# Second layer-norm bookkeeping of the output-projection stage, and ordering and group boundaries of the first-FFN activation pipeline

A Trainium2 kernel in raw Bass for eight cores, reviewed for correctness before it was run.

## The reference

~~~python
import numpy as np
import jax
import jax.numpy as jnp
def _softmax(x, axis=-1):
    return jax.nn.softmax(x, axis=axis)
def _gelu(x):
    return jax.nn.gelu(x, approximate=True)
def _silu(x):
    return jax.nn.silu(x)
def _sigmoid(x):
    return jax.nn.sigmoid(x)
def _layernorm(x, axis=-1, eps=1e-5):
    m = jnp.mean(x, axis=axis, keepdims=True)
    v = jnp.var(x, axis=axis, keepdims=True)
    return (x - m) / jnp.sqrt(v + eps)
def _scatter_add(tgt, idx, src, axis=0):
    return tgt.at[idx].add(src)
def _segment_sum(src, seg, n):
    return jax.ops.segment_sum(src, seg, n)
kernel_name = 'mk_sandwich_d1_jaxref_1024_cb2dc1'
def setup_inputs(seed: int = 0):
    np.random.seed(seed)
    _w = jnp.asarray
    def _L0_attn_setup():
        import jax, jax.numpy as jnp
        import numpy as np
        import math
        H = 16
        HD = 64
        def get_slopes(n):
            def pow2(n):
                start = 2 ** (-2 ** (-(math.log2(n) - 3)))
                return [start * start ** i for i in range(n)]
            if math.log2(n).is_integer():
                return pow2(n)
            c = 2 ** math.floor(math.log2(n))
            return pow2(c) + get_slopes(2 * c)[0::2][:n - c]
        key = jax.random.key(seed)
        ks = jax.random.split(key, 6)
        b, n, d = (2, 2048, 1024)
        s = 1.0 / math.sqrt(d)
        return {'x': jax.random.normal(ks[0], (b, n, d), jnp.float32), 'Wq': jax.random.normal(ks[1], (d, d), jnp.float32) * s, 'Wk': jax.random.normal(ks[2], (d, d), jnp.float32) * s, 'Wv': jax.random.normal(ks[3], (d, d), jnp.float32) * s, 'Wo': jax.random.normal(ks[4], (d, d), jnp.float32) * s, 'bo': jnp.zeros((d,), jnp.float32)}
    _L0_attn_in = _L0_attn_setup()
    def _L0_ffn_setup():
        import jax, jax.numpy as jnp
        import numpy as np
        MANT_BITS = 8
        _PWL_X = jnp.linspace(-4.0, 4.0, 33, dtype=jnp.float32)
        _PWL_Y = 0.5 * _PWL_X * (1.0 + jax.lax.erf(_PWL_X / jnp.sqrt(jnp.float32(2.0))))
        def float2fix(x, mantissa_bits):
            s = jnp.float32(2.0 ** mantissa_bits)
            q = jnp.round(x * s) / s
            return x + jax.lax.stop_gradient(q - x)
        def pwlin_gelu_basic(x, mantissa_bits_in, mantissa_bits_out):
            xq = float2fix(x, mantissa_bits_in)
            y = jnp.interp(xq, _PWL_X, _PWL_Y)
            y = jnp.where(xq > 4.0, xq, jnp.where(xq < -4.0, jnp.float32(0.0), y))
            return float2fix(y, mantissa_bits_out)
        key = jax.random.key(seed)
        k_x, k_w1, k_b1, k_w2, k_b2 = jax.random.split(key, 5)
        dim, ff_dim = (1024, 4096)
        B, S = (32, 512)
        sc1 = 1.0 / np.sqrt(dim)
        sc2 = 1.0 / np.sqrt(ff_dim)
        return {'x': jax.random.normal(k_x, (B, S, dim), dtype=jnp.float32), 'w1': jax.random.uniform(k_w1, (dim, ff_dim), jnp.float32, -sc1, sc1), 'b1': jax.random.uniform(k_b1, (ff_dim,), jnp.float32, -sc1, sc1), 'w2': jax.random.uniform(k_w2, (ff_dim, dim), jnp.float32, -sc2, sc2), 'b2': jax.random.uniform(k_b2, (dim,), jnp.float32, -sc2, sc2)}
    _L0_ffn_in = _L0_ffn_setup()
    _d = {
        "L0_attn_x": _L0_attn_in["x"],
        "L0_attn_Wq": _L0_attn_in["Wq"],
        "L0_attn_Wk": _L0_attn_in["Wk"],
        "L0_attn_Wv": _L0_attn_in["Wv"],
        "L0_attn_Wo": _L0_attn_in["Wo"],
        "L0_attn_bo": _L0_attn_in["bo"],
        "L0_ffn_w1": _L0_ffn_in["w1"],
        "L0_ffn_b1": _L0_ffn_in["b1"],
        "L0_ffn_w2": _L0_ffn_in["w2"],
        "L0_ffn_b2": _L0_ffn_in["b2"],
    }
    _x0 = _d["L0_attn_x"]
    _d["L0_attn_x"] = jax.random.normal(jax.random.fold_in(jax.random.key(seed), 1), (4, 4096, 1024), dtype=_x0.dtype)
    del _x0
    return _d
def reference(L0_attn_x, L0_attn_Wq, L0_attn_Wk, L0_attn_Wv, L0_attn_Wo, L0_attn_bo, L0_ffn_w1, L0_ffn_b1, L0_ffn_w2, L0_ffn_b2):
    def _L0_attn_ref(x, Wq, Wk, Wv, Wo, bo):
        import jax, jax.numpy as jnp
        import numpy as np
        import math
        H = 16
        HD = 64
        def get_slopes(n):
            def pow2(n):
                start = 2 ** (-2 ** (-(math.log2(n) - 3)))
                return [start * start ** i for i in range(n)]
            if math.log2(n).is_integer():
                return pow2(n)
            c = 2 ** math.floor(math.log2(n))
            return pow2(c) + get_slopes(2 * c)[0::2][:n - c]
        b, n, d = x.shape
        def heads(w):
            return (x @ w).reshape(b, n, H, HD).transpose(0, 2, 1, 3)
        q, k, v = (heads(Wq), heads(Wk), heads(Wv))
        scores = jnp.einsum('bhqd,bhkd->bhqk', q, k)
        pos = jnp.arange(n)
        dist = jnp.abs(pos[None, :] - pos[:, None]).astype(scores.dtype)
        slopes = jnp.asarray(get_slopes(H), dtype=scores.dtype)
        scores = scores - slopes[:, None, None] * dist
        causal = pos[None, :] > pos[:, None]
        scores = jnp.where(causal, -jnp.inf, scores)
        attn = jax.nn.softmax(scores / math.sqrt(HD), axis=-1)
        ctx = jnp.einsum('bhqk,bhkd->bhqd', attn, v)
        ctx = ctx.transpose(0, 2, 1, 3).reshape(b, n, d)
        return ctx @ Wo + bo
    def _L0_ffn_ref(x, w1, b1, w2, b2):
        import jax, jax.numpy as jnp
        import numpy as np
        MANT_BITS = 8
        _PWL_X = jnp.linspace(-4.0, 4.0, 33, dtype=jnp.float32)
        _PWL_Y = 0.5 * _PWL_X * (1.0 + jax.lax.erf(_PWL_X / jnp.sqrt(jnp.float32(2.0))))
        def float2fix(x, mantissa_bits):
            s = jnp.float32(2.0 ** mantissa_bits)
            q = jnp.round(x * s) / s
            return x + jax.lax.stop_gradient(q - x)
        def pwlin_gelu_basic(x, mantissa_bits_in, mantissa_bits_out):
            xq = float2fix(x, mantissa_bits_in)
            y = jnp.interp(xq, _PWL_X, _PWL_Y)
            y = jnp.where(xq > 4.0, xq, jnp.where(xq < -4.0, jnp.float32(0.0), y))
            return float2fix(y, mantissa_bits_out)
        h = jnp.einsum('bsd,df->bsf', x, w1) + b1
        h = float2fix(h, MANT_BITS)
        h = pwlin_gelu_basic(h, MANT_BITS, MANT_BITS)
        h = float2fix(h, MANT_BITS)
        out = jnp.einsum('bsf,fd->bsd', h, w2) + b2
        return float2fix(out, MANT_BITS)
    x = L0_attn_x
    x = x + _layernorm(_L0_attn_ref(_layernorm(x, axis=-1), L0_attn_Wq, L0_attn_Wk, L0_attn_Wv, L0_attn_Wo, L0_attn_bo), axis=-1)
    x = x + _layernorm(_L0_ffn_ref(_layernorm(x, axis=-1), L0_ffn_w1, L0_ffn_b1, L0_ffn_w2, L0_ffn_b2), axis=-1)
    return x
~~~

## The kernel before

This version failed with a data race:

~~~text
RaceCondition: Single-core race (core 0)
READ(cr0_142) without proper synchronization with prior op WRITE(cr0_142) which is DVE instruction #963, but this READ is only synchronized with DVE instructions through #962.
Prior Instruction I-13677 : DVE TensorScalarPtr out=[dt.int32@cr0_142_set:[[512, 128], [1, 512]]] in=[dt.int32@cu0_136_set:[[512, 128], [1, 512]], 63] op0=AluOpType.bitwise_and reverse0=False op1=AluOpType.bypass reverse1=False apply_transpose=False is_tensor_scalar_addr=False is_scalar_tensor_tensor=False is_tensor_tensor_scan=False negate_second_output=False  update:S[sem_v]++1
Current Instruction I-13678 : DVE TensorScalarPtr wait:S[sem_g]>=209 out=[dt.float32@g1_0_148_set:[[512, 128], [1, 512]]] in=[dt.int32@cr0_142_set:[[512, 128], [1, 512]], 4, dt.float32@g1_0_148_set:[[512, 128], [1, 512]]] op0=AluOpType.mult reverse0=False op1=AluOpType.mult reverse1=False apply_transpose=False is_tensor_scalar_addr=False is_scalar_tensor_tensor=True is_tensor_tensor_scan=False negate_second_output=False  update:S[sem_v]++1
~~~

~~~python
import contextlib
import itertools
import numpy as np
import ml_dtypes
import concourse.bass as bass
import concourse.mybir as mybir
from concourse.bass_utils import run_bass_kernel_spmd
F32 = mybir.dt.float32
BF16 = mybir.dt.bfloat16
I32 = mybir.dt.int32
AF = mybir.ActivationFunctionType
ALU = mybir.AluOpType
B, N, D = 4, 4096, 1024
H = 16
FF = 4096
NP = 16
MYN = NP * 128
NG = 4
HP = H // 2
SLOPES = [2.0 ** (-0.5 * (i + 1)) for i in range(H)]
MSHIFT = 12.0
RMAGIC = 12582912.0
SB0 = 16512
def build_nc():
    nc = bass.Bass("TRN2", target_bir_lowering=False)
    ap = lambda nm, shp, ty, kind: nc.dram_tensor(nm, shp, ty, kind=kind).ap()
    x_d = ap("x_full", [N, D], F32, "ExternalInput")
    wqkv_d = ap("wqkv", [3, HP, 128, 1024], F32, "ExternalInput")
    wo_d = ap("wo", [128, 8 * 1024], F32, "ExternalInput")
    w1_d = ap("w1", [32 * 128, 1024], F32, "ExternalInput")
    w2_d = ap("w2", [FF, D], F32, "ExternalInput")
    b1_d = ap("b1", [128, 32], F32, "ExternalInput")
    bo_d = ap("bo", [1, D], F32, "ExternalInput")
    b2_d = ap("b2", [1, D], F32, "ExternalInput")
    ident_d = ap("identc", [128, 128], BF16, "ExternalInput")
    mask_d = ap("maskc", [128, 256], BF16, "ExternalInput")
    bias_d = ap("biasc", [128, H * 16], F32, "ExternalInput")
    cfac_d = ap("cfacc", [128, H], F32, "ExternalInput")
    zcol_d = ap("zcolc", [128, H * 2], BF16, "ExternalInput")
    sel_d = ap("selc", [128, 3], F32, "ExternalInput")
    out_d = ap("out", [MYN, D], F32, "ExternalOutput")
    x2_d = ap("x2scr", [MYN, D], F32, "Internal")
    w1b_d = ap("w1bf", [32 * 128, 1024], BF16, "Internal")
    ENG = ("sync", "tensor", "vector", "scalar", "gpsimd")
    ops = {e: [] for e in ENG}
    seen = {e: {} for e in ENG}
    own = {"tensor": "t", "vector": "v", "scalar": "s", "gpsimd": "g"}
    cnt = {s: 0 for s in own.values()}
    semh = {}
    def put(eng, fn, after=(), inc=False):
        need = {}
        for tok in after:
            if tok is not None and tok[1] > max(seen[eng].get(tok[0], 0), need.get(tok[0], 0)):
                need[tok[0]] = tok[1]
        seen[eng].update(need)
        todo = list(need.items())
        for s, v in todo[:-1]:
            ops[eng].append(lambda io, s=s, v=v: io.wait_ge(semh[s], v))
        last = todo[-1] if todo else None
        tok = None
        if inc:
            cnt[own[eng]] += 1
            tok = (own[eng], cnt[own[eng]])
        def run(io, last=last, fn=fn, tok=tok):
            i = fn(io)
            if last:
                i.wait_op(semh[last[0]], last[1], "sem-ge")
            if tok:
                i.then_inc(semh[tok[0]], 1)
        ops[eng].append(run)
        return tok
    def dma(eng, out, in_, sem, after=()):
        need = {}
        for tok in after:
            if tok is not None and tok[1] > max(seen[eng].get(tok[0], 0), need.get(tok[0], 0)):
                need[tok[0]] = tok[1]
        seen[eng].update(need)
        for s, v in need.items():
            ops[eng].append(lambda io, s=s, v=v: io.wait_ge(semh[s], v))
        cnt[sem] = cnt.get(sem, 0) + 16
        ops[eng].append(lambda io: io.dma_start(out=out, in_=in_).then_inc(semh[sem], 16))
        return (sem, cnt[sem])
    addr = {"at": SB0}
    def sb(nm, cols, ty, at=None):
        size = cols * (2 if ty == BF16 else 4)
        if at is None:
            at = addr["at"]
            addr["at"] = (at + size + 31) // 32 * 32
        return nc.alloc_sbuf_tensor_at(nm, [128, cols], ty, offset=at)
    ident = sb("ident", 128, BF16)
    mask = sb("mask", 256, BF16)
    biasT = sb("biasT", H * 16, F32)
    cfac = sb("cfac", H, F32)
    zcol = sb("zcol", H * 2, BF16)
    sel = sb("sel", 3, F32)
    b1s = sb("b1s", 32, F32)
    borow = sb("borow", D, BF16)
    b2row = sb("b2row", D, BF16)
    ones = sb("ones", 128, BF16)
    nhalf = sb("nhalf", 1, F32)
    q25 = sb("q25", 1, F32)
    NS = 4
    bst = [sb(f"bst{i}", 12, F32) for i in range(NS)]
    mv = [sb(f"mv{i}", 2, F32) for i in range(NS)]
    rs = [sb(f"rs{i}", 3, F32) for i in range(NS)]
    nm = [sb(f"nm{i}", 1, F32) for i in range(NS)]
    zt = [sb(f"zt{i}", 4, F32) for i in range(2)]
    rz = [sb(f"rz{i}", 4, F32) for i in range(2)]
    R0 = addr["at"]
    R1 = R0 + 32 * 1024
    R2 = R1 + 64 * 1024
    R3 = R2 + 16 * 1024
    K = 1024
    ctx = sb("ctx", NP * D, BF16, R0)
    xlT = sb("xlT", 8 * N, BF16, R1)
    xst = [sb(f"xst{i}", D, F32, R2 + i * 4 * K) for i in range(3)]
    xl = [sb(f"xl{i}", D, BF16, R2 + (12 + 2 * i) * K) for i in range(2)]
    K2 = [[sb(f"K2_{b}{h}", MYN, BF16, R3 + (b * 2 + h) * 4 * K) for h in range(2)] for b in range(2)]
    Q2 = [[sb(f"Q2_{b}{h}", MYN, BF16, R3 + (16 + (b * 2 + h) * 4) * K) for h in range(2)] for b in range(2)]
    VB = 32 * 2 * 66
    Vb = [sb(f"V{b}", VB, BF16, R3 + 32 * K + b * VB * 2) for b in range(2)]
    r = R3 + 32 * K + 2 * VB * 2
    Wb = [[sb(f"W{b}{k}", 1024, BF16, r + (b * 3 + k) * 2 * K) for k in range(3)] for b in range(2)]
    kst = [sb(f"kst{i}", 512, BF16, r + (12 + i) * K) for i in range(4)]
    P = [sb(f"P{i}", 1024, BF16, r + (16 + 2 * i) * K) for i in range(4)]
    end_b = r + 24 * K
    bt = [sb(f"bt{i}", D, F32, R3 + i * 4 * K) for i in range(3)]
    bh = [sb(f"bh{i}", D, BF16, R3 + (12 + 2 * i) * K) for i in range(3)]
    w2s = sb("w2s", 32 * 1024, BF16, R1)
    wos = sb("wos", 8 * 1024, BF16, R2)
    xl2T = sb("xl2T", 8 * MYN, BF16, R3)
    ctxT = [sb(f"ctxT{i}", 1024, BF16, R3 + (32 + 2 * i) * K) for i in range(2)]
    xin = [sb(f"xin{i}", D, F32, R3 + (36 + 4 * i) * K) for i in range(2)]
    x2 = [sb(f"x2_{i}", D, F32, R3 + (44 + 4 * i) * K) for i in range(2)]
    xl2 = [sb(f"xl2_{i}", D, BF16, R3 + (52 + 2 * i) * K) for i in range(2)]
    xm = [sb(f"xm{i}", D, F32, R3 + (56 + 4 * i) * K) for i in range(2)]
    hq = sb("hq", 32 * 512, BF16, R3 + 32 * K)
    x2in = [sb(f"x2in{i}", D, F32, R0 + 4 * i * K) for i in range(2)]
    osb = [sb(f"osb{i}", D, F32, R0 + (8 + 4 * i) * K) for i in range(2)]
    ot = [sb(f"ot{i}", D, F32, R0 + (16 + 4 * i) * K) for i in range(2)]
    w1s = [sb(f"w1s{i}", 1024, BF16, R0 + (24 + 2 * i) * K) for i in range(4)]
    CH0 = [R3 + 64 * K, R3 + 74 * K, R2]
    NC_ = 3
    cu = [sb(f"cu{i}", 512, I32, CH0[i]) for i in range(NC_)]
    cs = [sb(f"cs{i}", 512, I32, CH0[i] + 2 * K) for i in range(NC_)]
    cr = [sb(f"cr{i}", 512, I32, CH0[i] + 4 * K) for i in range(NC_)]
    g0 = [sb(f"g0_{i}", 512, F32, CH0[i] + 6 * K) for i in range(NC_)]
    g1 = [sb(f"g1_{i}", 512, F32, CH0[i] + 8 * K) for i in range(NC_)]
    assert max(end_b, R3 + 84 * K) <= 229368, max(end_b, R3 + 84 * K)
    stk = contextlib.ExitStack()
    e = stk.enter_context
    with stk:
        ps = lambda s, nm_, cols, ty: s.enter_context(nc.psum_tensor(nm_, [128, cols], ty))
        base = contextlib.ExitStack()
        pj = [ps(base, f"pj{i}", 512, F32) for i in range(2)]
        acc = [ps(base, f"acc{i}", 512, F32) for i in range(2)]
        st_a = contextlib.ExitStack()
        pT = [ps(st_a, f"pT{i}", 1024, BF16) for i in range(4)]
        st_a.close()
        st_b = contextlib.ExitStack()
        S = [ps(st_b, f"S{i}", 1024, F32) for i in range(2)]
        st_b.close()
        base.close()
        st_c = contextlib.ExitStack()
        pW = [ps(st_c, f"pW{i}", 1024, F32) for i in range(2)]
        pU = [ps(st_c, f"pU{i}", 1024, BF16) for i in range(2)]
        pF = [ps(st_c, f"pF{i}", 512, F32) for i in range(2)]
        st_c.close()
        t_c = None
        for dst, src in ((ident, ident_d), (mask, mask_d), (biasT, bias_d), (cfac, cfac_d),
                         (zcol, zcol_d), (sel, sel_d), (b1s, b1_d)):
            t_c = dma("sync", dst[:], src, "cl")
        for i in range(3):
            t_c = dma("sync", bt[0][i:i + 1, :], bo_d, "cl")
            t_c = dma("sync", bt[1][i:i + 1, :], b2_d, "cl")
        def load_w(hp, after=()):
            t = None
            for k in range(3):
                t = dma("gpsimd", Wb[hp % 2][k][:], wqkv_d[k, hp], f"w{hp % 2}", after)
            return t
        t_w = {0: load_w(0), 1: load_w(1)}
        put("vector", lambda io: io.memset(ones[:], 1.0))
        put("vector", lambda io: io.memset(nhalf[:], -0.5))
        put("vector", lambda io: io.memset(q25[:], 0.25))
        put("vector", lambda io: io.memset(borow[:], 0.0))
        put("vector", lambda io: io.memset(b2row[:], 0.0))
        for b in range(2):
            vv = Vb[b][:].rearrange("p (o t x c) -> p o t x c", o=2, t=NP, x=2)
            put("vector", lambda io, vv=vv: io.memset(vv[:, 0, :, :, 64:65], 1.0))
            t_vset = put("vector", lambda io, vv=vv: io.memset(vv[:, 0, :, :, 65:66], 0.0), inc=True)
        t_b1 = put("vector", lambda io: io.tensor_scalar(
            out=b1s[:], in0=b1s[:], scalar1=256.0, scalar2=None, op0=ALU.mult),
            after=[t_c, t_vset], inc=True)
        p3 = slice(0, 3)
        t_b1 = put("vector", lambda io: io.tensor_scalar(
            out=bt[1][p3, :], in0=bt[1][p3, :], scalar1=256.0, scalar2=None, op0=ALU.mult), inc=True)
        for src, dst in ((bt[0], borow), (bt[1], b2row)):
            t = put("vector", lambda io, s=src: io.tensor_copy(out=bh[0][p3, :], in_=s[p3, :]),
                    after=[t_b1], inc=True)
            t = put("vector", lambda io, s=src: io.tensor_tensor(
                out=s[p3, :], in0=s[p3, :], in1=bh[0][p3, :], op=ALU.subtract), after=[t], inc=True)
            t = put("vector", lambda io, s=src: io.tensor_copy(out=bh[1][p3, :], in_=s[p3, :]),
                    after=[t], inc=True)
            t = put("vector", lambda io, s=src: io.tensor_tensor(
                out=bt[2][p3, :], in0=s[p3, :], in1=bh[1][p3, :], op=ALU.subtract), after=[t], inc=True)
            t = put("vector", lambda io: io.tensor_scalar(
                out=bt[2][p3, :], in0=bt[2][p3, :], scalar1=sel[p3, 2:3], scalar2=None, op0=ALU.mult),
                after=[t], inc=True)
            t = put("vector", lambda io: io.scalar_tensor_tensor(
                out=bt[2][p3, :], in0=bh[1][p3, :], scalar=sel[p3, 1:2], in1=bt[2][p3, :],
                op0=ALU.mult, op1=ALU.add), after=[t], inc=True)
            t_b1 = put("vector", lambda io, d=dst: io.scalar_tensor_tensor(
                out=d[p3, :], in0=bh[0][p3, :], scalar=sel[p3, 0:1], in1=bt[2][p3, :],
                op0=ALU.mult, op1=ALU.add), after=[t], inc=True)
        t_brow = t_b1
        sn = {"i": 0}
        slot_free = [[] for _ in range(NS)]
        def stats(halves, after):
            k = sn["i"] % NS
            sn["i"] += 1
            a = list(after) + slot_free[k]
            put("vector", lambda io: io.bn_stats(out=bst[k][:, 0:6], in_=halves[0]), after=a)
            t = put("vector", lambda io: io.bn_stats(out=bst[k][:, 6:12], in_=halves[1]), inc=True)
            return k, t
        def stats2(k, t, neg=False, eps=1e-5):
            t = put("vector", lambda io: io.bn_aggr(
                out=mv[k][:], in_=bst[k][:].rearrange("p (a b) -> p a b", b=6)), after=[t], inc=True)
            t = put("gpsimd", lambda io: io.tensor_scalar(
                out=rs[k][:, 1:2], in0=mv[k][:, 1:2], scalar1=eps, scalar2=None, op0=ALU.add),
                after=[t], inc=True)
            t = put("gpsimd", lambda io: io.tensor_tensor(
                out=rs[k][:, 0:1], in0=rs[k][:, 1:2], in1=nhalf[:], op=ALU.pow),
                after=[t, t_vset], inc=True)
            if neg:
                t2 = put("gpsimd", lambda io: io.tensor_scalar(
                    out=rs[k][:, 2:3], in0=mv[k][:, 0:1], scalar1=-1.0, scalar2=None, op0=ALU.mult),
                    inc=True)
                t = put("gpsimd", lambda io: io.tensor_tensor(
                    out=nm[k][:], in0=rs[k][:, 2:3], in1=rs[k][:, 0:1], op=ALU.mult),
                    after=[t2], inc=True)
            return t
        xlT3 = xlT[:].rearrange("p (c n) -> p c n", c=8)
        t_xT = {}
        xfree, xlfree, pTfree = [None] * 3, [None] * 2, [None] * 4
        def ln_load(t):
            return dma("sync", xst[t % 3][:], x_d[t * 128:(t + 1) * 128, :], f"x{t % 3}",
                       [xfree[t % 3]])
        def ln_a(t, t_x):
            k, tk = stats((xst[t % 3][:, 0:512], xst[t % 3][:, 512:1024]), [t_x])
            return k, stats2(k, tk)
        def ln_b(t, k, t_r):
            tn = put("vector", lambda io: io.tensor_scalar(
                out=xl[t % 2][:], in0=xst[t % 3][:], scalar1=mv[k][:, 0:1], scalar2=rs[k][:, 0:1],
                op0=ALU.subtract, op1=ALU.mult), after=[t_r, xlfree[t % 2]], inc=True)
            xfree[t % 3] = tn
            slot_free[k] = [tn]
            tm = None
            for c in range(8):
                tm = put("tensor", lambda io, c=c: io.transpose(
                    pT[t % 4][:, c * 128:(c + 1) * 128], xl[t % 2][:, c * 128:(c + 1) * 128], ident[:]),
                    after=[tn, pTfree[t % 4], t_c] if c == 0 else (), inc=(c == 7))
            xlfree[t % 2] = tm
            col = (t % 2) * MYN + (t // 2) * 128
            te = put("scalar", lambda io: io.copy(
                out=xlT3[:, :, col:col + 128], in_=pT[t % 4][:].rearrange("p (c n) -> p c n", c=8)),
                after=[tm], inc=True)
            pTfree[t % 4] = te
            t_xT[t] = te
        pjn = {"i": 0}
        pjfree = [None, None]
        ksn = {"i": 0}
        kstfree = [None] * 4
        kq_t = {}
        v_t = {}
        att_end = {}
        def proj_units(hp, ev):
            pb = hp % 2
            gate = lambda: att_end.get(hp - 2)
            zv = Vb[pb][:].rearrange("p (o t x c) -> p o t x c", o=2, t=NP, x=2)
            def kq(kind, blk):
                b = pjn["i"] % 2
                pjn["i"] += 1
                s = ksn["i"] % 4
                ksn["i"] += 1
                w = 0 if kind == "q" else 1
                col = blk * 512 + (MYN if kind == "ko" else 0)
                t = None
                last = 2 * (blk * 4 + 3) + (1 if kind == "ko" else 0)
                for c in range(8):
                    t = put("tensor", lambda io, c=c: io.matmul(
                        pj[b][:], Wb[pb][w][:, c * 128:(c + 1) * 128], xlT3[:, c, col:col + 512],
                        start=(c == 0), stop=(c == 7)),
                        after=[pjfree[b], t_w[hp], t_xT[last]] if c == 0 else (), inc=(c == 7))
                    if c % 2 == 1 and c < 7:
                        yield
                if ev == "scalar":
                    t = put("scalar", lambda io: io.copy(out=kst[s][:], in_=pj[b][:]),
                            after=[t, kstfree[s]], inc=True)
                else:
                    t = put("vector", lambda io: io.tensor_copy(out=kst[s][:], in_=pj[b][:]),
                            after=[t, kstfree[s]], inc=True)
                pjfree[b] = t
                dst = Q2 if kind == "q" else K2
                rows = {"q": (0, 64), "k": (0,), "ko": (64,)}[kind]
                for hh in range(2):
                    for r0 in rows:
                        t2 = dma("sync", dst[pb][hh][r0:r0 + 64, blk * 512:(blk + 1) * 512],
                                 kst[s][hh * 64:hh * 64 + 64, :], f"k{s}", [t, gate(), t_brow])
                kstfree[s] = t2
                kq_t[hp, kind, blk] = t2
                yield
            def v(o, blk):
                b = pjn["i"] % 2
                pjn["i"] += 1
                t = None
                for i in range(4):
                    tl = blk * 4 + i
                    col = tl * 128 + (MYN if o else 0)
                    for c in range(8):
                        t = put("tensor", lambda io, c=c, i=i, col=col: io.matmul(
                            pj[b][:, i * 128:(i + 1) * 128], xlT3[:, c, col:col + 128],
                            Wb[pb][2][:, c * 128:(c + 1) * 128], start=(c == 0), stop=(c == 7)),
                            after=[pjfree[b], t_w[hp], t_xT[2 * (blk * 4 + 3) + o]] if c == 0 else (),
                            inc=(c == 7 and i == 3))
                    if i < 3:
                        yield
                dst = zv[:, o, blk * 4:blk * 4 + 4, :, 0:64]
                src = pj[b][:].rearrange("p (t x c) -> p t x c", t=4, x=2)
                if o:
                    for hh in range(2):
                        h = hp * 2 + hh
                        if ev == "scalar":
                            t2 = put("scalar", lambda io, hh=hh, h=h: io.activation(
                                out=dst[:, :, hh], in_=src[:, :, hh], func=AF.Copy,
                                scale=cfac[:, h:h + 1]), after=[t, gate()], inc=True)
                        else:
                            t2 = put("vector", lambda io, hh=hh, h=h: io.tensor_scalar(
                                out=dst[:, :, hh], in0=src[:, :, hh], scalar1=cfac[:, h:h + 1],
                                scalar2=None, op0=ALU.mult), after=[t, gate()], inc=True)
                elif ev == "scalar":
                    t2 = put("scalar", lambda io: io.copy(out=dst, in_=src), after=[t, gate()], inc=True)
                else:
                    t2 = put("vector", lambda io: io.tensor_copy(out=dst, in_=src),
                             after=[t, gate()], inc=True)
                pjfree[b] = t2
                v_t[hp, o, blk] = t2
                yield
            def zfill():
                t = None
                for hh in range(2):
                    h = hp * 2 + hh
                    t = put("gpsimd", lambda io, hh=hh, h=h: io.tensor_copy(
                        out=zv[:, 1, :, hh, 64:66],
                        in_=zcol[:, h * 2:h * 2 + 2].unsqueeze(1).broadcast_to([128, NP, 2])),
                        after=[t_c, gate()], inc=True)
                v_t[hp, "z"] = t
                yield
            us = []
            for blk in range(NG):
                us += [kq("k", blk), kq("ko", blk), kq("q", blk), v(0, blk), v(1, blk)]
            us.insert(3, zfill())
            return us
        Sfree = [None, None]
        Pfree = [None] * 4
        accfree = [None, None]
        zn = {"i": 0}
        steps = [(hp, hh, g, j) for hp in range(HP) for hh in range(2) for g in range(NG)
                 for j in range(4 * g + 4)]
        p_t = {}
        def qk_exp(i):
            hp, hh, g, j = steps[i]
            pb, h = hp % 2, hp * 2 + hh
            d = max(0, j - 4 * g)
            c0 = d * 128
            s, p = i % 2, i % 4
            t = None
            for o in range(2):
                r0 = o * 64
                t = put("tensor", lambda io, o=o, r0=r0: io.matmul(
                    S[s][:, o * 512 + c0:(o + 1) * 512],
                    K2[pb][hh][r0:r0 + 64, j * 128:(j + 1) * 128],
                    Q2[pb][hh][r0:r0 + 64, g * 512 + c0:(g + 1) * 512], start=True, stop=True),
                    after=[Sfree[s], kq_t[hp, "q", g], kq_t[hp, "ko", j // 4], kq_t[hp, "k", j // 4]]
                    if o == 0 else (), inc=(o == 1))
            col = h * 16 + j - 4 * g + 12
            P3 = P[p][:].rearrange("p (o c) -> p o c", o=2)
            t = put("scalar", lambda io: io.activation(
                out=P3[:, :, c0:512], in_=S[s][:].rearrange("p (o c) -> p o c", o=2)[:, :, c0:512],
                func=AF.Exp, bias=biasT[:, col:col + 1], scale=0.125), after=[t, Pfree[p]], inc=True)
            Sfree[s] = t
            if j >= 4 * g:
                t = put("vector", lambda io: io.tensor_tensor(
                    out=P3[:, :, c0:c0 + 128], in0=P3[:, :, c0:c0 + 128],
                    in1=mask[:].rearrange("p (o c) -> p o c", o=2), op=ALU.mult),
                    after=[t, t_c], inc=True)
            p_t[i] = t
        def av(i):
            hp, hh, g, j = steps[i]
            pb, h = hp % 2, hp * 2 + hh
            d = max(0, j - 4 * g)
            p = i % 4
            a = (h * NG + g) % 2
            zv = Vb[pb][:].rearrange("p (o t x c) -> p o t x c", o=2, t=NP, x=2)
            first = True
            t = None
            todo = [(o, q) for o in range(2) for q in range(d, 4)]
            for o, q in todo:
                lastmm = (o, q) == todo[-1]
                t = put("tensor", lambda io, o=o, q=q, st=(j == 0 and first), sp=(j == 4 * g + 3 and lastmm):
                        io.matmul(acc[a][:, q * 66:(q + 1) * 66],
                                  P[p][:, o * 512 + q * 128:o * 512 + (q + 1) * 128],
                                  zv[:, o, j, hh, :], start=st, stop=sp, skip_group_check=True),
                        after=[p_t[i], accfree[a], v_t[hp, 0, j // 4], v_t[hp, 1, j // 4], v_t[hp, "z"],
                               t_vset] if first else (), inc=lastmm)
                first = False
            Pfree[p] = t
            att_end[hp] = t
            if j < 4 * g + 3:
                return
            k = zn["i"] % 2
            zn["i"] += 1
            A3 = acc[a][:, 0:264].rearrange("p (q c) -> p q c", c=66)
            tz = put("vector", lambda io: io.tensor_copy(
                out=zt[k][:], in_=A3[:, :, 64]), after=[t], inc=True)
            tz = put("vector", lambda io: io.tensor_tensor(
                out=zt[k][:], in0=zt[k][:], in1=A3[:, :, 65], op=ALU.add), after=[tz], inc=True)
            tz = put("vector", lambda io: io.reciprocal(out=rz[k][:], in_=zt[k][:]), after=[tz], inc=True)
            c3 = ctx[:].rearrange("p (t c) -> p t c", t=NP)
            accfree[a] = put("vector", lambda io: io.tensor_tensor(
                out=c3[:, 4 * g:4 * g + 4, h * 64:(h + 1) * 64], in0=A3[:, :, 0:64],
                in1=rz[k][:].unsqueeze(2).broadcast_to([128, 4, 64]), op=ALU.mult),
                after=[tz], inc=True)
        units0 = proj_units(0, "scalar")
        ublk = [units0[0:6], units0[6:11], units0[11:16], units0[16:21]]
        pend = None
        t_load = {t: ln_load(t) for t in range(2)}
        for t in range(32):
            k, t_r = ln_a(t, t_load[t])
            if pend:
                ln_b(*pend)
            if t + 2 < 32:
                t_load[t + 2] = ln_load(t + 2)
            pend = (t, k, t_r)
            if t % 8 == 1 and t > 8:
                for u in ublk[t // 8 - 1]:
                    for _ in u:
                        pass
        ln_b(*pend)
        for u in ublk[3]:
            for _ in u:
                pass
        t_ev0 = pjfree[(pjn["i"] - 1) % 2]
        proj_end = ("t", cnt["t"])
        t_w1 = None
        for i in range(4):
            t_w1 = dma("gpsimd", w1b_d[i * 1024:(i + 1) * 1024, :], w1_d[i * 1024:(i + 1) * 1024, :], "w1c")
        t_wo = dma("gpsimd", wos[:], wo_d, "wo", [xfree[0], xfree[1], xfree[2], xlfree[0], xlfree[1]])
        Sfree = [t_ev0, t_ev0]
        per = len(steps) // HP
        cost = lambda i: 0.19 + 2 * (512 - 128 * max(0, steps[i][3] - 4 * steps[i][2])) * 0.00083
        tot = sum(cost(i) for i in range(per))
        gen, done, spent = iter(()), 0, 0.0
        for i in range(len(steps)):
            hp = steps[i][0]
            if i % per == 0:
                if hp + 2 < HP:
                    t_w[hp + 2] = load_w(hp + 2, [proj_end])
                if hp + 1 < HP:
                    gen = itertools.chain(*proj_units(hp + 1, "vector"))
                done, spent = 0, 0.0
            qk_exp(i)
            if i >= 2:
                av(i - 2)
            spent += cost(i)
            while hp + 1 < HP and done < 81 and done < 81 * spent / (0.95 * tot):
                next(gen, None)
                done += 1
            if i % per == per - 1 and hp + 1 < HP:
                for _ in gen:
                    pass
                proj_end = ("t", cnt["t"])
                if hp + 1 == HP - 1:
                    for f in range(0, 32, 4):
                        t_w2 = dma("gpsimd", w2s[:, f * 1024:(f + 4) * 1024].rearrange("p (f d) -> p f d", f=4),
                                   w2_d[f * 128:(f + 4) * 128, :].rearrange("(f p) d -> p f d", p=128),
                                   "w2", [proj_end])
        av(len(steps) - 2)
        av(len(steps) - 1)
        t_att = att_end[HP - 1]
        t_ctx = ("v", cnt["v"])
        ctx3 = ctx[:].rearrange("p (t c) -> p t c", t=NP)
        xl2T3 = xl2T[:].rearrange("p (c n) -> p c n", c=8)
        pUfree = [t_ctx, t_ctx]
        un = {"i": 0}
        pWfree = [t_ctx, t_ctx]
        ctxTfree, xinfree, xmfree, xl2free = ([t_ctx, t_ctx] for _ in range(4))
        x2free = [[t_ctx], [t_ctx]]
        C = {}
        t_x2s = {}
        t_x2T = {}
        def c_transpose(src, ready):
            u = un["i"] % 2
            un["i"] += 1
            tm = None
            for c in range(8):
                tm = put("tensor", lambda io, c=c: io.transpose(
                    pU[u][:, c * 128:(c + 1) * 128], src[:, c * 128:(c + 1) * 128], ident[:]),
                    after=list(ready) + [pUfree[u]] if c == 0 else (), inc=(c == 7))
            return u, tm
        def c_load(j):
            C[j, "x"] = dma("sync", xin[j % 2][:], x_d[2 * j * 128:(2 * j + 1) * 128, :], f"xi{j % 2}",
                            [xinfree[j % 2]])
        def c0(j):
            u, tm = c_transpose(ctx3[:, j, :], [t_ctx])
            te = put("scalar", lambda io: io.copy(out=ctxT[j % 2][:], in_=pU[u][:]),
                     after=[tm, ctxTfree[j % 2]], inc=True)
            pUfree[u] = te
            C[j, "ct"] = te
        def c1(j):
            b = j % 2
            t = None
            for c in range(8):
                for hf in range(2):
                    put("tensor", lambda io, c=c, hf=hf: io.matmul(
                        pW[b][:, hf * 512:(hf + 1) * 512], ctxT[b][:, c * 128:(c + 1) * 128],
                        wos[:, c * 1024 + hf * 512:c * 1024 + (hf + 1) * 512],
                        start=(c == 0), stop=False),
                        after=[C[j, "ct"], pWfree[b], t_wo] if c == 0 and hf == 0 else ())
            for hf in range(2):
                t = put("tensor", lambda io, hf=hf: io.matmul(
                    pW[b][:, hf * 512:(hf + 1) * 512], ones[:], borow[:, hf * 512:(hf + 1) * 512],
                    start=False, stop=True), after=[t_brow], inc=True)
            ctxTfree[b] = t
            k, tk = stats((pW[b][:, 0:512], pW[b][:, 512:1024]), [t])
            C[j, "k"] = k
            C[j, "r"] = stats2(k, tk, neg=True)
            C[j, "xm"] = put("scalar", lambda io: io.activation(
                out=xm[b][:], in_=xin[b][:], func=AF.Identity, bias=nm[k][:], scale=1.0),
                after=[C[j, "r"], C[j, "x"], xmfree[b]], inc=True)
            xinfree[b] = C[j, "xm"]
        def c2(j):
            b, k = j % 2, C[j, "k"]
            t = None
            for hf in range(2):
                sl = slice(hf * 512, (hf + 1) * 512)
                t = put("vector", lambda io, sl=sl: io.scalar_tensor_tensor(
                    out=x2[b][:, sl], in0=pW[b][:, sl], scalar=rs[k][:, 0:1], in1=xm[b][:, sl],
                    op0=ALU.mult, op1=ALU.add), after=[C[j, "xm"], C[j, "r"]] + x2free[b], inc=True)
            pWfree[b] = t
            xmfree[b] = t
            slot_free[k] = [t]
            t_x2s[j] = dma("sync", x2_d[j * 128:(j + 1) * 128, :], x2[b][:], f"xs{b}", [t])
            k, tk = stats((x2[b][:, 0:512], x2[b][:, 512:1024]), [t])
            C[j, "k2"] = k
            C[j, "r2"] = stats2(k, tk, neg=True)
        def c3(j):
            b, k = j % 2, C[j, "k2"]
            t = put("scalar", lambda io: io.activation(
                out=xl2[b][:], in_=x2[b][:], func=AF.Identity, bias=nm[k][:], scale=rs[k][:, 0:1]),
                after=[C[j, "r2"], xl2free[b]], inc=True)
            slot_free[k] = [t]
            C[j, "xl2"] = t
        def c4(j):
            b = j % 2
            u, tm = c_transpose(xl2[b], [C[j, "xl2"]])
            xl2free[b] = tm
            te = put("scalar", lambda io: io.copy(
                out=xl2T3[:, :, j * 128:(j + 1) * 128],
                in_=pU[u][:].rearrange("p (c n) -> p c n", c=8)), after=[tm], inc=True)
            pUfree[u] = te
            t_x2T[j] = te
        c_load(0)
        c_load(1)
        c0(0)
        for n in range(NP + 3):
            if n + 1 < NP:
                c0(n + 1)
            if n < NP:
                c1(n)
                if n + 2 < NP:
                    c_load(n + 2)
            if 0 <= n - 1 < NP:
                c2(n - 1)
                c3(n - 1)
                x2free[(n - 1) % 2] = [t_x2s[n - 1], C[n - 1, "xl2"]]
            if 0 <= n - 2 < NP:
                c4(n - 2)
        t_c1v, t_c1s, t_c1t = ("v", cnt["v"]), ("s", cnt["s"]), ("t", cnt["t"])
        hqv = hq[:].rearrange("p (a b t c) -> p a b t c", a=8, b=4, t=4)
        def slot_of(g, ft):
            if g % 2 == 0:
                return hqv[:, ft % 8, ft // 8]
            return hqv[:, ft % 8, :, ft // 8]
        w1free = [t_c1t] * 4
        pFfree = [t_c1v, t_c1v]
        ch_free = [[t_c1v, t_c1t] for _ in range(NC_)]
        t_hq = {}
        hq_free = {(-1, 0): [t_c1s, t_c1t, t_x2s[NP - 2], t_x2s[NP - 1]]}
        w1n = {"i": 0}
        t_w1l = {}
        order = [(g, ft) for g in range(NG) for ft in range(32)]
        def w1_load(n):
            s = n % 4
            ft = order[n][1]
            t_w1l[n] = dma("sync", w1s[s][:], w1b_d[ft * 128:(ft + 1) * 128, :], f"w1{s}",
                           [w1free[s], t_w1, t_c1v])
        F = {}
        def f_mm(n):
            g, ft = order[n]
            b = n % 2
            t = None
            for c in range(8):
                t = put("tensor", lambda io, c=c: io.matmul(
                    pF[b][:], w1s[n % 4][:, c * 128:(c + 1) * 128], xl2T3[:, c, g * 512:(g + 1) * 512],
                    start=(c == 0), stop=(c == 7)),
                    after=[t_w1l[n], pFfree[b], t_x2T[4 * g + 3]] if c == 0 else (), inc=(c == 7))
                if c % 4 == 3 and c < 7:
                    yield
            w1free[n % 4] = t
            if n + 4 < len(order):
                w1_load(n + 4)
            k = n % NC_
            t = put("scalar", lambda io: io.activation(
                out=cu[k][:], in_=pF[b][:], func=AF.Identity, bias=b1s[:, ft:ft + 1], scale=256.0),
                after=[t] + ch_free[k], inc=True)
            pFfree[b] = t
            F[n, "u"] = t
        def f_a(n):
            k = n % NC_
            t1 = put("vector", lambda io: io.tensor_scalar(
                out=cs[k][:], in0=cu[k][:], scalar1=-64, scalar2=None, op0=ALU.bitwise_and),
                after=[F[n, "u"]], inc=True)
            F[n, "r"] = put("vector", lambda io: io.tensor_scalar(
                out=cr[k][:], in0=cu[k][:], scalar1=63, scalar2=None, op0=ALU.bitwise_and), inc=True)
            t = put("scalar", lambda io: io.activation(
                out=g0[k][:], in_=cs[k][:], func=AF.Gelu, bias=0.0, scale=1.0 / 256), after=[t1], inc=True)
            t = put("scalar", lambda io: io.activation(
                out=g1[k][:], in_=cs[k][:], func=AF.Gelu, bias=q25[:], scale=1.0 / 256), inc=True)
            F[n, "d"] = put("gpsimd", lambda io: io.tensor_tensor(
                out=g1[k][:], in0=g1[k][:], in1=g0[k][:], op=ALU.subtract), after=[t], inc=True)
        def f_b(n):
            k = n % NC_
            F[n, "m"] = put("vector", lambda io: io.scalar_tensor_tensor(
                out=g1[k][:], in0=cr[k][:], scalar=4.0, in1=g1[k][:], op0=ALU.mult, op1=ALU.mult),
                after=[F[n, "d"]], inc=True)
        def f_c(n):
            k = n % NC_
            F[n, "y"] = put("vector", lambda io: io.scalar_tensor_tensor(
                out=cs[k][:], in0=g0[k][:], scalar=256.0, in1=g1[k][:], op0=ALU.mult, op1=ALU.add),
                after=[F[n, "m"]], inc=True)
        def f_d(n):
            g, ft = order[n]
            k = n % NC_
            t = put("vector", lambda io: io.tensor_copy(
                out=slot_of(g, ft), in_=cs[k][:].rearrange("p (t c) -> p t c", t=4)),
                after=[F[n, "y"]] + hq_free.get((g - 1, ft // 8), []), inc=True)
            ch_free[k] = [t]
            t_hq[n] = t
        t_x2l, x2infree, osbfree, otfree, pOfree = {}, [t_c1s] * 2, [t_c1s] * 2, [t_c1s] * 2, [t_c1v] * 2
        def x2_load(j):
            t_x2l[j] = dma("sync", x2in[j % 2][:], x2_d[j * 128:(j + 1) * 128, :], f"xr{j % 2}",
                           [x2infree[j % 2], t_x2s[j], t_c1t])
        def o_mm(g, tl):
            j = 4 * g + tl
            b = j % 2
            t = None
            for ft in range(32):
                for hf in range(2):
                    put("tensor", lambda io, ft=ft, hf=hf: io.matmul(
                        pW[b][:, hf * 512:(hf + 1) * 512], slot_of(g, ft)[:, tl, :],
                        w2s[:, ft * 1024 + hf * 512:ft * 1024 + (hf + 1) * 512],
                        start=(ft == 0), stop=False),
                        after=[t_hq[32 * g + ft], pOfree[b], t_w2] if hf == 0 else ())
                if ft % 2 == 1:
                    yield
            for hf in range(2):
                t = put("tensor", lambda io, hf=hf: io.matmul(
                    pW[b][:, hf * 512:(hf + 1) * 512], ones[:], b2row[:, hf * 512:(hf + 1) * 512],
                    start=False, stop=True), inc=True)
            hq_free[g, tl] = [t]
            F[j, "o"] = t
            yield
        def o_a(j):
            b = j % 2
            t = None
            for hf in range(2):
                sl = slice(hf * 512, (hf + 1) * 512)
                t = put("vector", lambda io, sl=sl: io.tensor_scalar(
                    out=osb[b][:, sl], in0=pW[b][:, sl], scalar1=RMAGIC, scalar2=RMAGIC,
                    op0=ALU.add, op1=ALU.subtract), after=[F[j, "o"], osbfree[b]], inc=True)
            pOfree[b] = t
            F[j, "oa"] = t
        def o_b(j):
            b = j % 2
            k, tk = stats((osb[b][:, 0:512], osb[b][:, 512:1024]), [F[j, "oa"]])
            F[j, "ok"] = k
            F[j, "or"] = stats2(k, tk, neg=True, eps=1e-5 * 65536.0)
            F[j, "ox"] = put("scalar", lambda io: io.activation(
                out=ot[b][:], in_=x2in[b][:], func=AF.Identity, bias=nm[k][:], scale=1.0),
                after=[F[j, "or"], t_x2l[j], otfree[b]], inc=True)
            x2infree[b] = F[j, "ox"]
            if j + 2 < NP:
                x2_load(j + 2)
        def o_c(j):
            b, k = j % 2, F[j, "ok"]
            t = put("vector", lambda io: io.scalar_tensor_tensor(
                out=ot[b][:], in0=osb[b][:], scalar=rs[k][:, 0:1], in1=ot[b][:],
                op0=ALU.mult, op1=ALU.add), after=[F[j, "ox"], F[j, "or"]], inc=True)
            osbfree[b] = t
            slot_free[k] = [t]
            otfree[b] = dma("sync", out_d[j * 128:(j + 1) * 128, :], ot[b][:], f"o{b}", [t])
        for n in range(4):
            w1_load(n)
        x2_load(0)
        x2_load(1)
        late = []
        def tick():
            if late:
                late.pop(0)()
        def ff1(n):
            for _ in f_mm(n):
                yield
            if n >= 1:
                f_b(n - 1)
            f_a(n)
            if n >= 1:
                f_c(n - 1)
            tick()
            if n >= 1:
                f_d(n - 1)
            yield
        def fin(n):
            f_b(n)
            f_c(n)
            f_d(n)
        def run(gen):
            for _ in gen:
                pass
        def both(a, b):
            a, b = iter(a), iter(b)
            da = db = False
            while not (da and db):
                if not da:
                    da = next(a, 0) == 0
                if not db:
                    db = next(b, 0) == 0
        def group1(g, fts):
            for ft in fts:
                yield from ff1(32 * g + ft)
        def group2(g, tl):
            yield from o_mm(g, tl)
            j = 4 * g + tl
            late.extend([lambda: o_a(j), lambda: o_b(j), lambda: None, lambda: o_c(j)])
        run(group1(0, range(32)))
        for g in range(NG):
            fin(32 * g + 31)
            run(group2(g, 0))
            for tl in range(1, 4):
                if g + 1 < NG:
                    both(group1(g + 1, range(8 * (tl - 1), 8 * tl)), group2(g, tl))
                else:
                    while late:
                        tick()
                    run(group2(g, tl))
            if g + 1 < NG:
                run(group1(g + 1, range(24, 32)))
        while late:
            tick()
        for s, v in otfree:
            ops["sync"].append(lambda io, s=s, v=v: io.wait_ge(semh[s], v))
        for s in cnt:
            semh[s] = e(nc.semaphore(f"sem_{s}"))
        BLOCK = e(nc.Block())
        @BLOCK.sync
        def _(io):
            for f in ops["sync"]:
                f(io)
        @BLOCK.tensor
        def _(io):
            for f in ops["tensor"]:
                f(io)
        @BLOCK.vector
        def _(io):
            for f in ops["vector"]:
                f(io)
        @BLOCK.scalar
        def _(io):
            for f in ops["scalar"]:
                f(io)
        @BLOCK.gpsimd
        def _(io):
            for f in ops["gpsimd"]:
                f(io)
    return nc
_NC_CACHE = {}
def _constants(par):
    ident = np.eye(128, dtype=ml_dtypes.bfloat16)
    sl = np.array(SLOPES)
    idx = np.arange(16)
    p = np.arange(128)
    dist = 256.0 * (idx[None, None, :] - 12) + p[:, None, None] - 448.0
    biasc = (sl[None, :, None] / 8.0 * dist - MSHIFT).reshape(128, H * 16).astype(np.float32)
    fac = np.exp(sl / 8.0 * (128.0 if par == 0 else -128.0))
    cfac = np.tile(fac[None, :], (128, 1)).astype(np.float32)
    hi = fac.astype(np.float32).astype(ml_dtypes.bfloat16)
    lo = (fac.astype(np.float32) - hi.astype(np.float32)).astype(ml_dtypes.bfloat16)
    zcol = np.tile(np.stack([hi, lo], 1).reshape(1, 2 * H), (128, 1)).astype(ml_dtypes.bfloat16)
    mask = np.zeros((128, 256), dtype=ml_dtypes.bfloat16)
    mask[:, 0:128] = p[:, None] <= p[None, :]
    mask[:, 128:256] = par
    sel = np.zeros((128, 3), dtype=np.float32)
    sel[0:3, 0:3] = np.eye(3)
    return ident, mask, biasc, cfac, zcol, sel
def kernel(L0_attn_x, L0_attn_Wq, L0_attn_Wk, L0_attn_Wv, L0_attn_Wo, L0_attn_bo,
           L0_ffn_w1, L0_ffn_b1, L0_ffn_w2, L0_ffn_b2):
    f32 = lambda a: np.asarray(a, dtype=np.float32)
    x = np.ascontiguousarray(f32(L0_attn_x))
    perm = lambda w: f32(w).reshape(8, 128, HP, 128).transpose(2, 1, 0, 3).reshape(HP, 128, 1024)
    wqkv = np.ascontiguousarray(np.stack([perm(L0_attn_Wq), perm(L0_attn_Wk), perm(L0_attn_Wv)]))
    wo = np.ascontiguousarray(f32(L0_attn_Wo).reshape(8, 128, D).transpose(1, 0, 2).reshape(128, 8 * D))
    w1 = np.ascontiguousarray(
        f32(L0_ffn_w1).reshape(8, 128, 32, 128).transpose(2, 1, 0, 3).reshape(32 * 128, 1024))
    w2 = np.ascontiguousarray(f32(L0_ffn_w2))
    b1 = np.ascontiguousarray(f32(L0_ffn_b1).reshape(32, 128).T)
    bo = np.ascontiguousarray(f32(L0_attn_bo).reshape(1, D))
    b2 = np.ascontiguousarray(f32(L0_ffn_b2).reshape(1, D))
    if "nc" not in _NC_CACHE:
        _NC_CACHE["nc"] = build_nc()
    nc = _NC_CACHE["nc"]
    in_maps = []
    for c in range(8):
        b, par = c // 2, c % 2
        xp = x[b].reshape(NP, 2, 128, D)
        if par:
            xp = xp[:, ::-1]
        ident, mask, biasc, cfac, zcol, sel = _constants(par)
        in_maps.append({
            "x_full": np.ascontiguousarray(xp.reshape(N, D)), "wqkv": wqkv, "wo": wo,
            "w1": w1, "w2": w2, "b1": b1, "bo": bo, "b2": b2,
            "identc": ident, "maskc": mask, "biasc": biasc, "cfacc": cfac, "zcolc": zcol, "selc": sel,
        })
    res = run_bass_kernel_spmd(nc, in_maps, core_ids=list(range(8)))
    out = np.empty((B, N, D), dtype=np.float32)
    for c in range(8):
        b, par = c // 2, c % 2
        o = res.results[c]["out"].reshape(NP, 128, D)
        out[b].reshape(NP, 2, 128, D)[:, par] = o
    return out
~~~

## The change

The kernel runs a whole attention-plus-FFN block per core with hand-placed semaphores, tracing closures into one list per engine and replaying them later. The change gives the second layer-norm's statistics slot its own name, so that the deferred residual instruction keeps the slot of the first norm. It makes the multiply on `cr` wait for the instruction that writes `cr`. It also runs the delayed activation steps of the last tile of each token group only once, in `fin`, and no longer again at the start of the next group.

~~~diff
--- before.py
+++ after.py
@@ -549,11 +549,11 @@
             pWfree[b] = t
             xmfree[b] = t
             slot_free[k] = [t]
             t_x2s[j] = dma("sync", x2_d[j * 128:(j + 1) * 128, :], x2[b][:], f"xs{b}", [t])
-            k, tk = stats((x2[b][:, 0:512], x2[b][:, 512:1024]), [t])
-            C[j, "k2"] = k
-            C[j, "r2"] = stats2(k, tk, neg=True)
+            k2, tk = stats((x2[b][:, 0:512], x2[b][:, 512:1024]), [t])
+            C[j, "k2"] = k2
+            C[j, "r2"] = stats2(k2, tk, neg=True)
         def c3(j):
             b, k = j % 2, C[j, "k2"]
             t = put("scalar", lambda io: io.activation(
                 out=xl2[b][:], in_=x2[b][:], func=AF.Identity, bias=nm[k][:], scale=rs[k][:, 0:1]),
@@ -641,9 +641,9 @@
         def f_b(n):
             k = n % NC_
             F[n, "m"] = put("vector", lambda io: io.scalar_tensor_tensor(
                 out=g1[k][:], in0=cr[k][:], scalar=4.0, in1=g1[k][:], op0=ALU.mult, op1=ALU.mult),
-                after=[F[n, "d"]], inc=True)
+                after=[F[n, "r"], F[n, "d"]], inc=True)
         def f_c(n):
             k = n % NC_
             F[n, "y"] = put("vector", lambda io: io.scalar_tensor_tensor(
                 out=cs[k][:], in0=g0[k][:], scalar=256.0, in1=g1[k][:], op0=ALU.mult, op1=ALU.add),
@@ -719,15 +719,16 @@
                 late.pop(0)()
         def ff1(n):
             for _ in f_mm(n):
                 yield
-            if n >= 1:
+            more = n % 32 > 0
+            if more:
                 f_b(n - 1)
             f_a(n)
-            if n >= 1:
+            if more:
                 f_c(n - 1)
             tick()
-            if n >= 1:
+            if more:
                 f_d(n - 1)
             yield
         def fin(n):
             f_b(n)
~~~

## The check

The check is the build for the chip, then a run in the instruction-level simulator with its race detector on. The run must end, and the outputs must be finite and agree with the reference within bounds. The ways it can end:

A. it passes
B. a data race: two accesses to the same memory (SBUF, PSUM or DRAM) that nothing orders, a PSUM bank conflict among them
C. a semaphore race: a wait that different increments can meet, or an increment or clear that is not ordered with a wait and can change what the wait sees
D. deadlock or hang: instructions wait on each other for ever, whether the build finds the cycle, the simulator stops, or the run times out
E. NaN or inf turns up in an output or on the way
F. wrong values: finite, but they differ from the reference by more than the check allows
G. a read of memory that was never written or still holds another tile's data, or an access out of bounds
H. the build refuses the kernel: no space, an operand or instruction that the hardware rules do not allow, or a check of the builder such as low-precision accumulation
I. the chip stops the program with an error

## The review, before the run

**Where the old run stopped.** Vector instructions before the FFN number 25 for setup, 128 for the first norm, 680 for attention and projection, and 128 for the output stage, or 961 in all. #962 and #963 are therefore `cs` and `cr` of FFN tile 0. The detector had accepted everything earlier, so the FFN stage is the unproven part, along with all values.

**The reported race.** `after=[F[n, "r"], F[n, "d"]]` now waits on the vector semaphore for `cr` and on the Pool semaphore for the difference. In steady state `f_d(n-2)` has already waited for `y(n-2)`, which is traced after `cr(n-1)`. The missing wait therefore showed only at the start of a group. The new token covers n = 0, 32, 64 and 96.

**Late binding.** Lambdas run after tracing, so any name rebound later in the same call is dangerous. In `c2` the lambda reads `rs[k]`, and `k` is no longer rebound now that `k2` exists. The lambdas in `kq`, `v`, `qk_exp`, `av`, `c1`, `f_mm`, `o_mm`, `o_b` and `o_c` use call-local names assigned once, or defaults such as `c=c`, `hf=hf`. The rebound `t` appears in no deferred lambda there. `ln_b` uses `t` but keeps it, storing tokens in `tn`, `tm`, `te`.

**Once per tile.** `more = n % 32 > 0` skips tile 32g−1 at each group start, and `fin(32 * g + 31)` handles that tile. Each of the 128 tiles gets `f_a` to `f_d` exactly once. Every `t_hq[32*g+ft]` exists before `o_mm(g, 0)` is traced.

**Chunk buffers, three deep.** `cu[k]` for tile n+3 waits on `ch_free[k]`, the `f_d(n)` token, traced in `ff1(n+1)` or `fin`. That token follows every reader of `cs`, `cr`, `g0` and `g1` of tile n. `f_c` overwrites `cs` after `m`, which follows `d`, which follows both Gelu reads. The third chunk lies over `wos`; `t_c1t` covers its readers.

**`hq` reuse.** Even groups write `hqv[:, a, ft//8]` and odd groups write `hqv[:, a, :, ft//8]`. `o_mm(g, tl)` with even g frees t = tl for all b; with odd g it frees b = tl for all t. The next group's tiles 8·tl to 8·tl+7 write exactly that region and wait on `hq_free[g-1, ft//8]`. At the first group, `f_d(0)` waits for the scalar and tensor ends and both last `x2` stores, and the vector engine keeps that order afterwards.

**PSUM.** `pW[b]` holds two banks. `pOfree[b]` comes from `o_a(j-2)`, traced in time because each block of eight `ff1` calls ticks eight times against four late entries. `pF` alternates banks under `pFfree`. Interleaved FFN1 and FFN2 groups use separate banks. In `av` only the first matmul of the bank has start, and later columns overwrite where bits are clear, as the Trainium skill's PSUM page states.

**Statistics slots.** With four slots, the output-stage order c1(0), c1(1), c2(0), c1(2), c2(1) reuses slot 0 after `slot_free` was set in `c2(0)`. FFN2 uses one slot per tile, released in `o_c`.

**Deadlock.** Every token awaited belongs to an operation traced earlier, and each queue keeps trace order, so no cycle can form. Semaphore names do not collide ("w1", "w10", "w1c", "w2").

**Weights and layout.** The `w1`, `w2`, `wo` and `wqkv` layouts match their slices. Own and other key blocks, the parity mask and the `cfac` shift match the ALiBi distances.

**Numerics.** The largest exponent bias is about 447·0.0884−12 = 27.5, and the first query's is about −51.6; both are safe in fp32 and bf16. `cr*4*(g1-g0) + 256*g0` is the interpolation on the 0.25 grid in units of 1/256. FFN output has a standard deviation near 0.2, so one rounding step is about 0.02 after the norm. Some elements flip a step because of bf16, giving a relative error below one percent. The fp32-to-int32 conversion adds little even if it truncates.

**Least trusted place.** The rounding chain `cu` → `cs` → `hq` → `RMAGIC`, whose values no earlier run is shown to have compared.

Chances: A 80%, B 5%, C 1%, D 2%, E 2%, F 7%, G 1%, H 1%, I 1%.

Forecast: A

## The result

The version passed the check. It also gave the right result on a Trainium2 chip.

## Why

**The reported race.** The old report can be tied to tile 0 by counting. The vector queue holds 25 setup instructions, 128 for the first norm, 680 for attention and projection, and 128 for the output stage. That makes 961, so #962 is the `cs` write and #963 the `cr` write of FFN tile 0.

The Pool count agrees. It is 64 for the first norm, 16 for `zfill` and 128 for the output stage, 208 in all, so `sem_g>=209` is tile 0's subtract. That subtract follows the Gelu reads, which waited only for `cs`, so it proves vector progress through #962 and no further.

The new line `after=[F[n, "r"], F[n, "d"]]` adds the missing wait. Queue order on one engine did not count as that wait in the old run. Away from a group start, `f_d(n-1)` waits for `y(n-1)`, which comes after `cr(n)` in the vector queue, and that happens before `f_b(n)`.

**Deferred names in `c2`.** The lambda that reads `rs[k][:, 0:1]` runs only when the engine lists are replayed. In the old code `k, tk = stats(...)` rebound `k`, so the residual multiply would have read the slot of the second norm.

For j = 0 the slots are 0 for `c1(0)`, 1 for `c1(1)` and 2 for the second norm. `rs[2]` would then still hold a reciprocal deviation from the first norm's tile 30. That would be finite, ordered and wrong. The old run passed these instructions without a report and stopped later, at the read of what #963 wrote. The values of that state were never compared (not run). With `k2` the lambda keeps slot k.

**One completion per tile.** `fin(32 * g + 31)` finishes the last tile of a group. Under `if n >= 1`, `ff1(32)` would have finished tile 31 again. `f_b(31)` would multiply `g1` by `4*cr` a second time. `f_d(31)` would then rewrite an `hq` slot that `o_mm(0, 1)` to `o_mm(0, 3)` have yet to read. Wrong values would follow (not run). `more = n % 32 > 0` removes the repeat.

**`hq` across groups.** `slot_of` switches the roles of b and t between even and odd groups. After `o_mm(g, tl)` the freed region is exactly the one that tiles 8·tl to 8·tl+7 of the next group write. `hq_free.get((g - 1, ft // 8), [])` finds the token because `o_mm(g, tl)` is traced before those tiles. A wrong key would return an empty list and drop the wait without any error (not run).

**PSUM.** In `av`, start is set only when `j == 0 and first`, so the bank's bits are cleared once and the other columns overwrite first and then add. A start for each q would clear the bits of unfinished columns (not run). `pW[b]` is held by `pOfree[b]`. `o_a(j-2)` is traced before `o_mm(j)`, since four late entries meet eight ticks, and the last group drains `late` explicitly.

**Numbers.** `cr*4*(g1-g0) + 256*g0` is linear interpolation on a 0.25 grid in units of 1/256. `b2row` is scaled by 256 and the epsilon by 65536, so the last norm sees a consistently scaled input.

**Not settled.** All three edits arrived together, and no run shown has only one or two of them. The run therefore does not show separately that the `c2` or the `more` edit was needed; that rests on reading the code. The margin to the check's bounds is not shown, nor is the rounding used by the int32 conversion.

## On a chip

The chip run was also right, so the open question is only how far one good run carries to other runs. The Trainium skill's page "PSUM — Partial Sum Buffer" says that the written-bits persist from kernel to kernel and that bank collisions raise an error depending on timing. By the code, each accumulation opens with a start and each bank passes between engines under a semaphore, so neither should vary from run to run.

## The review in hindsight

The forecast was right. The deciding steps were the three that match the edits. The count to 961 fixed the old report at tile 0. The step "the lambda reads `rs[k]`, and `k` is no longer rebound now that `k2` exists" closed the silent fault. "Each of the 128 tiles gets `f_a` to `f_d` exactly once" closed the repeat.

The review also did not take the old run as proof of the output stage's values: it wrote that the FFN stage was the unproven part, "along with all values". That was apt, because the old `c2` code had got past the detector with a wrong slot.

One claim was left without arithmetic: that the fp32-to-int32 conversion "adds little even if it truncates". The passing run does not say which rounding is used, so the claim remains untested rather than confirmed.

## What to carry to other kernels

When instructions are recorded as closures and replayed later, check every name a closure reads for a later assignment in the same scope; a rebound slot index can give ordered, finite, wrong data that a race detector does not report. When a race report is fixed, count where it stood in the queue, because everything behind it is unproven and values before it were never compared. A wait on another engine covers the reader's own engine only as far as that chain waited for it: a token for an engine's earlier output does not cover its later one, even if the reader is that same engine.
